# A change to a kernel

A Trainium2 kernel in raw Bass. Each change is traced through the code before it is run; then its result is given, and at the end why.

## The inputs

The reference program's inputs, by name, type and shape:

~~~text
x: float32 [16, 112, 256]
ctx_1024: float32 [16, 375, 256]
L0_xattn_w_q: float32 [256, 256]
L0_xattn_b_q: float32 [256]
L0_xattn_w_kv: float32 [256, 512]
L0_xattn_b_kv: float32 [512]
L0_xattn_w_out: float32 [256, 256]
L0_xattn_b_out: float32 [256]
L0_ffn_gW1: float32 [256, 256]
L0_ffn_gb1: float32 [256]
L0_ffn_gW2: float32 [8, 256]
L0_ffn_gb2: float32 [8]
L0_ffn_eW1: float32 [8, 1024, 256]
L0_ffn_eb1: float32 [8, 1024]
L0_ffn_eW2: float32 [8, 256, 1024]
L0_ffn_eb2: float32 [8, 256]
~~~

## The kernel

This version passes the check below. Parts that the changes do not touch are left out, as marked.

~~~python
from contextlib import ExitStack
import concourse.bass as bass
from concourse import mybir
F32 = mybir.dt.float32
F32R = mybir.dt.float32r
BF16 = mybir.dt.bfloat16
I32 = mybir.dt.int32
ALU = mybir.AluOpType
ACT = mybir.ActivationFunctionType
AX_X = mybir.AxisListType.X
P = 128
B, NQ, C = 16, 112, 256
NKV = 375
KVE = NKV + 1
KVP = 384
CH = KVP // P
CHROWS = [P, P, NKV - 2 * P]
H, D = 16, 16
HH = H // 2
HQ = H // 4
SCALE = float(D) ** -0.5
EPS = 1e-5
MAGIC = 0x5EF759DF
ROOT_STEPS = 3
ROOTS = 3
ROOT_OPS = 1 + 4 * ROOT_STEPS
T = B * NQ
TT = T // P
PAT = NQ // 16
DFF, E = 1024, 8
IT = C // P
OT = DFF // P
GB = 4
NG = B // GB
GW = GB * NQ
VW = 2 * D
GCOLS = DFF + C + E
QROWS = 6 * D
SROWS = QROWS + 2
class Batch:
    def __init__(self, c, i=None):
        self.c, self.i = c, i
    def __add__(self, n):
        return Batch(self.c + n, self.i)
    @property
    def exists(self):
        return self.i is not None or 0 <= self.c < B
    def exists_from(self, first):
        return self.exists and (self.i is not None or self.c >= first)
    @property
    def slot(self):
        return self.c % 2
    def times(self, per, more=0, of=B):
        if self.i is None:
            return min(per * self.c + more, per * of)
        return self.i * (2 * per) + (per * self.c + more)
    def uses(self, per):
        if self.i is None:
            return per * (self.c // 2 + 1)
        return self.i * per + per * (self.c // 2 + 1)
FIRST_STEP, LOOP_STEP, LOOPS, LAST_STEP = -1, 2, 5, 17
EARLY = FIRST_STEP + 3
def steps(eng, step):
    for s in range(FIRST_STEP, LOOP_STEP):
        step(Batch(s))
    with eng.Fori(0, LOOPS) as i:
        for s in range(LOOP_STEP, LOOP_STEP + 2):
            step(Batch(s, i))
    for s in range(LOOP_STEP + 2 * LOOPS, LAST_STEP + 1):
        step(Batch(s))
def need(eng, sem, value):
    if isinstance(value, int) and value <= 0:
        return
    eng.wait_ge(sem, value)
def build(nc, x, ctx_t, wq, wk, wv, wo, bo, gw1, small, gb2, w1, eb, w2, out):
    with ExitStack() as stack:
        def psum(name, shape, dt=F32):
            return stack.enter_context(nc.psum_tensor(name, shape, dt))
        def sem(name):
            return stack.enter_context(nc.semaphore(name))
        def size(shape, dt):
            n = 2 if dt == BF16 else 4
            for d in shape[1:]:
                n *= d
            return n
        class Region:
            def __init__(self, start, end):
                self.at, self.end = start, end
            def take(self, name, shape, dt):
                t = nc.alloc_sbuf_tensor_at(name, shape, dt, offset=self.at)
                self.at += (size(shape, dt) + 31) // 32 * 32
                assert self.at <= self.end, (name, self.at, self.end)
                return t
        start = (nc.sbuf_base + 31) // 32 * 32
        RAW = 2 * IT * 512 * 4
        W1B = 2 * 2 * IT * 512 * 4
        XTB = 2 * IT * T * 4
# ... lines 98 to 150 left out
        x_all = main.take("x_all", [NQ, B, C], F32)
        q_parts = nc.alloc_sbuf_tensor_at("q_parts", [P, NG, 3, GB, 2, NQ], BF16, offset=main.at)
        probs = main.take("probs", [P, 4, CH, HQ * NQ], F32)
        v_ones = main.take("v_ones", [P, 2, CH, H, VW], F32)
        q_stack = main.take("q_stack", [P, 2, H * NQ], BF16)
        k_stack = main.take("k_stack", [P, 2, H, KVP], BF16)
# ... lines 157 to 164 left out
        g_relu = gate.take("g_relu", [P, 2, GW], F32)
        h_sums = gate.take("h_sums", [P, 2, NG, NQ], F32)
        h_sum = gate.take("h_sum", [P, 2, NQ], F32)
        eb_sb = gate.take("eb_sb", [E, GCOLS], F32)
        pre = Region(at_w1, at_main)
        xq = pre.take("xq", [NQ, 2, GB, C], F32)
        xqt_high = pre.take("xqt_high", [P, 2, IT, GW], F32R)
        xqt_low = pre.take("xqt_low", [P, 2, IT, GW], F32R)
        q_f32 = pre.take("q_f32", [P, 2, GB, 2, NQ], F32)
        q_rest = pre.take("q_rest", [P, GB, 2, NQ], F32)
        q_stats = pre.take("q_stats", [NQ, B, 6], F32)
        minus_ones = pre.take("minus_ones", [P, 2 * 2 * H * KVP // P], BF16)
        WQ, WK, WV, WO, GW1 = range(5)
        k_dram = nc.dram_tensor("k_dram", [2, 3, D, H * KVP], BF16, kind="Internal").ap()
        q_dram = nc.dram_tensor("q_dram", [B, 3, D, H * NQ], BF16, kind="Internal").ap()
        xmid_dram = nc.dram_tensor("xmid_dram", [T, C], F32, kind="Internal").ap()
        gate_dram = nc.dram_tensor("gate_dram", [2 * NQ, GCOLS], F32, kind="Internal").ap()
# ... lines 182 to 189 left out
        ps_xt = banks[:, 7, C:C + 2 * NQ]
        x_loaded = [sem(f"x_loaded{g}") for g in range(NG)]
        w_loaded = [sem(f"w_loaded{n}") for n in range(5)]
        small_loaded, late_loaded = sem("small_loaded"), sem("late_loaded")
# ... lines 194 to 203 left out
        q_first_stored = sem("q_first_stored")
        q_stored = [sem(f"q_stored{g}") for g in range(NG)]
        c_loaded = [sem("c_loaded0"), sem("c_loaded1")]
        c_high_done, c_low_done = sem("c_high_done"), sem("c_low_done")
# ... lines 208 to 234 left out
        def three(pe, out_ap, left, right, tiles, stop_last=True):
            n = 0
            for a, b in ((0, 0), (0, 1), (1, 0)):
                for k in range(tiles):
                    last = pe.matmul(out_ap, left(a, k), right(b, k), start=(n == 0), stop=(n == 3 * tiles - 1))
                    n += 1
            return last
        def queries_stored(eng, g):
            if g == 0:
                eng.wait_ge(q_first_stored, 16)
            eng.wait_ge(q_stored[g], 16 * (GB - 1 if g == 0 else GB))
        L1N = 2 * E
        L2P = E // 2
        L2C = OT // 2
        NB1 = 7
        GATE_STEP = B - 1
        ROW_PARTS = [(DFF, GCOLS), (0, 512), (512, DFF)]
        ROW_BANKS = [7, 6, 7]
        def row_part(p, n):
            start, end = ROW_PARTS[n]
            return b1_rows[:, p, start:end] if end <= DFF else gates[:, p, :]
        block = stack.enter_context(nc.Block())
        @block.sync
        def _(sp):
            def load_x(g):
                sp.dma_start(x_all[:, GB * g:GB * g + GB, :],
                             x[GB * g:GB * g + GB].rearrange("b q c -> q b c")).then_inc(x_loaded[g], 16)
            def load_w(n, w):
                sp.dma_start(w_f32[:, n], w).then_inc(w_loaded[n], 16)
            def load_context(b):
                if not b.exists:
                    return
                need(sp, c_high_done, b.times(1, -1))
                need(sp, c_low_done, b.times(1, -1))
                dram = ctx_t[:, b.times(1), :, :] if b.i is None else ctx_t[:, bass.ds(b.times(1), 1), :, :]
                sp.dma_start(c_raw[:, b.slot, :, 0:NKV], dram).then_inc(c_loaded[b.slot], 16)
            def load_queries(b, h):
                if b.i is None and b.c < NG:
                    if b.c == 0:
                        sp.wait_ge(q_first_stored, 16)
                    else:
                        for g in range(b.c if b.c > 1 else 0, b.c + 1):
                            queries_stored(sp, g)
                need(sp, sc_mm, b.times(12, -24 + 6 * (h + 1)))
                cols = slice(h * HH * NQ, (h + 1) * HH * NQ)
                q = q_dram[b.times(1)] if b.i is None else q_dram[bass.ds(b.times(1), 1)].rearrange("a p d t -> (a p) d t")
                for row, part, reps in ((0, 0, 3), (3 * D, 1, 2), (5 * D, 2, 1)):
                    src = q[part:part + 1, :, cols].to_broadcast([reps, D, HH * NQ])
                    sp.dma_start(q_stack[row:row + reps * D, b.slot, cols], src).then_inc(stack_loaded[b.slot][h], 16)
            def load_keys(b, h):
                need(sp, k_stored, b.times(16, 16))
                need(sp, sc_mm, b.times(12, -24 + 6 * (h + 1)))
                k = k_dram[b.slot]
                for row, parts in ((0, 3), (3 * D, 2), (5 * D, 1)):
                    sp.dma_start(
                        k_stack[row:row + parts * D, b.slot, h * HH:(h + 1) * HH, :].rearrange("p h t -> p (h t)"),
                        k[0:parts, :, h * HH * KVP:(h + 1) * HH * KVP].rearrange("p d t -> (p d) t"),
                    ).then_inc(stack_loaded[b.slot][h], 16)
            def load_maxima(b, h):
                need(sp, max_copied, b.times(2, h + 1))
                sp.dma_start(q_stack[QROWS:SROWS, b.slot, h * HH * NQ:(h + 1) * HH * NQ],
                             max_rows[:, h, :]).then_inc(max_loaded[h], 16)
            def store_keys(b):
                for h in range(2):
                    need(sp, stack_loaded[b.slot][h], b.uses(96) + -96)
                need(sp, k3_done, b.times(1, 1))
                sp.dma_start(k_dram[b.slot].rearrange("p d (h t) -> (d h) p t", h=HH),
                             k_parts[:].rearrange("p k m t -> p k (m t)")).then_inc(k_stored, 16)
            def store_queries(g, batches, stored):
                sp.wait_ge(q3_done, g + 1)
                for j in batches:
                    sp.dma_start(q_dram[GB * g + j].rearrange("p d (h t) -> (d h) p t", h=HH),
                                 q_parts[:, g, :, j].rearrange("p k m t -> p k (m t)")).then_inc(stored, 16)
            load_x(0)
            load_w(WQ, wq)
            load_x(1)
            sp.wait_ge(pad_set, 1)
            load_context(Batch(0))
            load_w(WK, wk)
            load_x(2)
            load_x(3)
            sp.dma_start(small_sb[:], small).then_inc(small_loaded, 16)
            load_context(Batch(1))
            load_w(WV, wv)
            sp.wait_ge(minus_set, 1)
            sp.dma_start(k_stack[QROWS:SROWS].rearrange("p s h t -> p (s h t)"), minus_ones[:]).then_inc(stack_set, 16)
            load_w(WO, wo)
            sp.dma_start(bo_row[:], bo.to_broadcast([NQ, C])).then_inc(late_loaded, 16)
            sp.dma_start(gb2_sb[:], gb2).then_inc(late_loaded, 16)
            load_w(GW1, gw1)
            load_context(Batch(2))
            store_queries(0, range(1), q_first_stored)
            store_keys(Batch(0))
            for h in range(2):
                load_queries(Batch(0), h)
                load_keys(Batch(0), h)
            store_queries(0, range(1, GB), q_stored[0])
            for g in range(1, NG):
                store_queries(g, range(GB), q_stored[g])
            def step(s):
                if (s + -2).exists:
                    b = s + -2
                    need(sp, xmid_done, b.times(1, 1))
                    dst = xmid_dram.rearrange("(b q) c -> b q c", q=NQ)
                    dst = dst[b.times(1)] if b.i is None else dst[bass.ds(b.times(1), 1)].rearrange("a q c -> (a q) c")
                    sp.dma_start(dst, x_mid[:, b.slot, :]).then_inc(xmid_stored[b.slot], 16)
                b = s + 1
                if b.exists_from(1):
                    load_queries(b, 1)
                    load_keys(b, 1)
                if s.exists:
                    load_maxima(s, 1)
                load_context(s + 4)
                b = s + 2
                if b.exists:
                    store_keys(b)
                    load_queries(b, 0)
                if (s + 1).exists:
                    load_maxima(s + 1, 0)
                if b.exists:
                    load_keys(b, 0)
                if s.i is None and s.c == GATE_STEP:
                    sp.wait_ge(c_low_done, B)
                    sp.wait_ge(v_mm, CH * B)
                    sp.wait_ge(ident_set, 3)
                    sp.dma_start(eb_sb[:, 0:DFF + C], eb).then_inc(eb_loaded, 16)
                    sp.dma_start(eb_sb[:, DFF + C:GCOLS], ident_e[:]).then_inc(eb_loaded, 16)
                if s.i is None and s.c == 1:
                    for n in range(2):
                        sp.dma_start(w_raw[:, n], w1[n]).then_inc(raw_loaded[n], 16)
            steps(sp, step)
            def load_raw(freed, slot, src):
                sp.wait_ge(wl_done, freed)
                sp.dma_start(w_raw[:, slot], src).then_inc(raw_loaded[slot], 16)
            for n in range(2):
                load_raw(n + 1, n, w1[2 + n])
            for n, (start, end) in enumerate(ROW_PARTS):
                sp.wait_ge(g_row_done, n + 1)
                sp.dma_start(gate_dram.rearrange("(k q) c -> q k c", k=2)[:, :, start:end],
                             row_part(0, n)[0:NQ].unsqueeze(1).to_broadcast([NQ, 2, end - start])).then_inc(g_stored[n], 16)
            for n, (start, end) in enumerate(ROW_PARTS):
                if n == 1:
                    continue
                sp.wait_ge(g_stored[n], 16)
                if n == 0:
                    sp.wait_ge(g_stored[1], 16)
                for p in range(1, PAT):
                    for k in range(n, 2) if n == 0 else (2,):
                        start, end = ROW_PARTS[k]
                        sp.dma_start(row_part(p, k), gate_dram[16 * p:16 * p + P, start:end])\
# ... lines 385 to 401 left out
        def _(pool):
# ... lines 403 to 429 left out
            def key_rest(b):
                need(pool, k_evac, b.times(2, 2))
                pool.tensor_tensor(k_rest[:], k_f32[:], k_parts[:, 0, :, 0:KVE], ALU.subtract).then_inc(kr_done, 1)
            def key_third(b):
                need(pool, k2_done, b.times(1, 1))
                pool.tensor_tensor(k_parts[:, 2, :, 0:KVE], k_rest[:], k_parts[:, 1, :, 0:KVE], ALU.subtract)\
                    .then_inc(k3_done, 1)
            def context_low(b):
                need(pool, c_high_done, b.times(1, 1))
                pool.tensor_tensor(c_low[:, b.slot], c_raw[:, b.slot], c_high[:, b.slot], ALU.subtract)\
                    .then_inc(c_low_done, 1)
            def query_rest(g):
                pool.wait_ge(q_evac, 2 * (g + 1))
                need(pool, q3_done, g)
                pool.tensor_tensor(q_rest[:], q_f32[:, g % 2], q_parts[:, g, 0], ALU.subtract).then_inc(qr_done, 1)
            def low_part(r, slot, dst):
                pool.wait_ge(wh_done, r)
                pool.tensor_tensor(dst(1), w_raw[:, slot], dst(0), ALU.subtract).then_inc(wl_done, 1)
            pool.wait_ge(bits_halved, 1)
            inverse_root(0, GB, 0)
            context_low(Batch(0))
            pool.wait_ge(bits_halved, 2)
            inverse_root(GB, 2 * GB, ROOT_OPS)
            pool.wait_ge(bits_halved, 3)
            inverse_root(2 * GB, B, 2 * ROOT_OPS)
            context_low(Batch(1))
            key_rest(Batch(0))
            query_rest(0)
            key_third(Batch(0))
            for g in range(1, NG):
                query_rest(g)
            def step(s):
                b = s + 2
                if b.exists_from(1):
                    key_rest(b)
                    key_third(b)
                b = s + -1
                if b.exists:
                    if b.i is None and b.c == 0:
                        pool.wait_ge(bias_done, 1)
                    need(pool, xmid_done, b.times(1, 0))
                    src = x_all[:, b.times(1), :] if b.i is None else x_all[:, bass.ds(b.times(1), 1), :]
                    pool.tensor_tensor(x_bias[:], src, bias_row[:], ALU.add).then_inc(xb_done, 1)
                b = s + 3
                if b.exists_from(EARLY):
                    context_low(b)
                b = s + -1
                if b.exists:
                    need(pool, bits_halved, b.times(1, 1) + ROOTS)
                    inverse_root(0, 1, b.times(ROOT_OPS) + ROOT_OPS * ROOTS)
                if s.i is None and 0 <= s.c - GATE_STEP < 2:
                    n = s.c - GATE_STEP
                    low_part(n + 1, n, lambda part: w1_parts[:, n, part])
            steps(pool, step)
            def first_low(e):
                for s in range(2):
                    low_part(e * 2 + s + 1, s, lambda part: w1_parts[:, s, part])
# ... lines 487 to 498 left out
                    low_part(ep * L2C + (L1N + c + 1), c % 2,
                             lambda part: w2_parts[:, bass.ds(ep % 2, 1), c, part].rearrange("p s a n -> p (s a) n"))
        @block.scalar
        def _(act):
            def weight_high(n):
                act.wait_ge(w_loaded[n], 16)
                act.activation(w_high[:, n], w_f32[:, n], ACT.Copy).then_inc(w_high_done, 1)
            def query_high(g):
                act.wait_ge(q_tr, g + 1)
                need(act, q_mm, 2 * (g - 1))
                act.activation(xqt_high[:, g % 2], ps_qt[g % 2][:, :, 0:GW], ACT.Copy).then_inc(q_xhigh, 1)
            def query_evac(g, m):
                if m == 0:
                    need(act, qr_done, g - 1)
                act.wait_ge(q_mm, 2 * g + m + 1)
                ps = ps_q[:, m, 0:GW].rearrange("p (b t) -> p b t", b=GB)
                act.activation(q_f32[:, g % 2, :, m, :], ps, ACT.Identity, bias=bq_sb[:, m:m + 1])
                act.activation(q_parts[:, g, 0, :, m, :], ps, ACT.Identity, bias=bq_sb[:, m:m + 1])\
                    .then_inc(q_evac, 1)
            def context_high(b):
                need(act, c_loaded[b.slot], b.uses(16))
                need(act, v_mm, b.times(3, -3))
                act.activation(c_high[:, b.slot], c_raw[:, b.slot], ACT.Copy).then_inc(c_high_done, 1)
            def exp(b, u):
                if not b.exists:
                    return
                if b.i is None and (b.c, u) == (0, 0):
                    for g in range(NG):
                        queries_stored(act, g)
                need(act, sc_mm, b.times(12, u + 1))
                need(act, pv_mm, b.times(4, -4 + u // CH + 1))
                act.activation(probs[:, u // CH, u % CH], ps_sc[:, u % 2, 0:HQ * NQ], ACT.Exp,
                               scale=SCALE).then_inc(exp_done, 1)
            def key_evac(b, m):
                key_copy(b, m)
                key_first(b, m)
            def key_copy(b, m):
                if b.exists:
                    need(act, k_mm, b.times(2, m + 1))
                    need(act, kr_done, b.times(1, 0))
                    act.activation(k_f32[:, m, :], ps_w[:, 0:KVE], ACT.Identity, bias=bk_sb[:, m:m + 1])
            def key_first(b, m):
                if b.exists:
                    need(act, k_stored, b.times(16))
                    act.activation(k_parts[:, 0, m, 0:KVE], ps_w[:, 0:KVE], ACT.Identity, bias=bk_sb[:, m:m + 1])\
                        .then_inc(k_evac, 1)
            def value_evac(b, c, chunks):
                if b.exists:
                    n = CHROWS[c + chunks - 1]
                    need(act, v_mm, b.times(3, c + chunks))
                    need(act, pv_mm, b.times(4, -4))
                    if c + chunks == CH:
                        need(act, xt_mm, b.times(1, -2))
                    act.activation(v_ones[0:n, b.slot, c:c + chunks, :, 0:D],
                                   ps_w[0:n, 0:chunks * C].rearrange("p (c h d) -> p c h d", c=chunks, h=H), ACT.Copy)\
                        .then_inc(v_evac, 1)
            def max_copy(b, h):
                if b.exists:
                    need(act, max_tr, b.times(2, h + 1))
                    need(act, max_loaded[h], b.times(16))
                    act.activation(max_rows[:, h, :], ps_max_t, ACT.Copy).then_inc(max_copied, 1)
            def high_part(loaded, slot, dst):
                act.wait_ge(raw_loaded[slot], loaded)
                act.activation(dst, w_raw[:, slot], ACT.Copy).then_inc(wh_done, 1)
            def gate_hidden(g):
                for m in range(2):
                    n = 2 * g + m
                    act.wait_ge(g_mm, n + 1)
                    need(act, g_part, n - 1)
                    act.activation(g_relu[:, m, :], banks[:, n % 4, 0:GW], ACT.Relu, bias=gb1_sb[:, m:m + 1])\
                        .then_inc(g_relu_done, 1)
            def step(s):
                old, last, nxt, new = s + -2, s + -1, s + 1, s + 3
                exp(s, 0)
                max_copy(s, 1)
                if last.exists:
                    need(act, pv_mm, last.times(4, 4))
                    need(act, o_tr, last.times(1))
                    act.activation(o_full[:], ps_o[:, 0:4 * NQ], ACT.Copy).then_inc(o_copied, 1)
                if nxt.exists_from(1):
                    value_evac(nxt, 0, 2)
                exp(s, 1)
                exp(s, 2)
                if nxt.exists_from(1):
                    value_evac(nxt, 2, 1)
                if old.exists:
                    need(act, xt_mm, old.times(1, 1))
                    at = old.times(NQ)
                    dst = xt_parts[:, 0, :, at:at + NQ] if old.i is None else xt_parts[:, 0, :, bass.ds(at, NQ)]
                    act.activation(dst, ps_xt.rearrange("p (a t) -> p a t", a=2), ACT.Copy)\
                        .then_inc(xt_high_done, 1)
                exp(s, 3)
                exp(s, 4)
                exp(s, 5)
                if new.exists_from(EARLY):
                    context_high(new)
                if last.exists:
                    need(act, ot_mm, last.times(1, 1))
                    act.activation(ot_high[:], ps_w[:, 0:2 * NQ].rearrange("p (a t) -> p a t", a=2), ACT.Copy)\
                        .then_inc(ot_high_done, 1)
                exp(s, 6)
                max_copy(nxt, 0)
                exp(s, 7)
                exp(s, 8)
                key_copy(new, 0)
                exp(s, 9)
                key_first(new, 0)
                exp(s, 10)
                exp(s, 11)
                key_evac(new, 1)
                if s.i is None and s.c >= GATE_STEP:
                    n = s.c - GATE_STEP
                    if n < 2:
                        high_part(16, n, w1_parts[:, n, 0])
                    gate_hidden(n)
            act.wait_ge(pad_set, 1)
            weight_high(WQ)
            context_high(Batch(0))
            weight_high(WK)
            context_high(Batch(1))
            weight_high(WV)
            query_high(0)
            act.wait_ge(small_loaded, 16)
            for m in range(2):
                key_evac(Batch(0), m)
                query_evac(0, m)
            query_high(1)
            query_high(2)
            value_evac(Batch(0), 0, 2)
            value_evac(Batch(0), 2, 1)
            for g in range(1, NG):
                for m in range(2):
                    query_evac(g, m)
# ... lines 632 to 635 left out
            for m in range(2):
                key_evac(Batch(1), m)
            steps(act, step)
            gate_hidden(NG - 1)
            act.wait_ge(g_gate_mm, 1)
            act.wait_ge(late_loaded, 16 * 2)
# ... lines 642 to 651 left out
            def second_high(pair, c):
                if pair == 0 and c >= 2:
                    act.wait_ge(z1_mm, TT * (L1N - 3 + c))
                high_part(16 * (E + 2 * pair + c // 2 + 1), c % 2, w2_parts[:, pair, c, 0])
            for c in range(L2C - 1):
                second_high(0, c)
            for t in range(TT):
# ... lines 659 to 661 left out
                if t == 1:
                    second_high(0, L2C - 1)
                if t % 2 == 1 and 1 < t < 2 * L2C + 2:
                    second_high(1, t // 2 - 1)
            with act.Fori(2, L2P) as ep:
# ... lines 667 to 671 left out
        def _(dve):
            def halve_bits(start, end, aggregated, count):
                value, of = aggregated
                n = slice(start, end)
                dve.wait_ge(of, value)
                dve.tensor_scalar(half_var[:, n], mean_var[:, n, 1], EPS, 0.5, ALU.add, ALU.mult)\
                    .then_inc(eps_added, 1)
                dve.wait_ge(eps_added, count)
                dve.tensor_scalar(half_bits[:, n], half_var[:, n].bitcast(I32), 1, None,
                                  ALU.logical_shift_right).then_inc(bits_halved, 1)
            def query_stats(groups):
                for g in groups:
                    dve.wait_ge(x_loaded[g], 16)
                    for b in range(GB * g, GB * g + GB):
                        dve.bn_stats(q_stats[:, b, :], x_all[:, b, :]).then_inc(q_stat, 1)
                for b in range(GB * groups[0], GB * groups[-1] + GB):
                    dve.wait_ge(q_stat, b + 1)
                    dve.bn_aggr(mean_var[:, b, :], q_stats[:, b, :]).then_inc(q_aggr, 1)
                halve_bits(GB * groups[0], GB * groups[-1] + GB, (GB * groups[-1] + GB, q_aggr), groups[0] + 1)
            def query_norm(g):
                dve.wait_ge(root_done, ROOT_OPS * min(g + 1, ROOTS))
                need(dve, q_tr, g - 1)
                for j in range(GB):
                    b = GB * g + j
                    dve.tensor_scalar(xq[:, g % 2, j, :], x_all[:, b, :], mean_var[:, b, 0:1],
                                      rstd[:, b:b + 1], ALU.subtract, ALU.mult).then_inc(q_norm, 1)
            def query_low(g):
                dve.wait_ge(q_xhigh, g + 1)
                need(dve, q_mm, 2 * (g - 1))
                dve.tensor_tensor(xqt_low[:, g % 2], ps_qt[g % 2][:, :, 0:GW], xqt_high[:, g % 2], ALU.subtract)\
                    .then_inc(q_xlow, 1)
            def query_parts(g):
                dve.wait_ge(qr_done, g + 1)
                dve.tensor_copy(q_parts[:, g, 1], q_rest[:]).then_inc(q2_done, 1)
                dve.wait_ge(q2_done, g + 1)
                dve.tensor_tensor(q_parts[:, g, 2], q_rest[:], q_parts[:, g, 1], ALU.subtract)\
                    .then_inc(q3_done, 1)
            def weight_low(n):
                dve.wait_ge(w_high_done, n + 1)
                dve.tensor_tensor(w_low[:, n], w_f32[:, n], w_high[:, n], ALU.subtract).then_inc(w_low_done[n], 1)
            def key_second(b):
                need(dve, kr_done, b.times(1, 1))
                dve.tensor_copy(k_parts[:, 1, :, 0:KVE], k_rest[:]).then_inc(k2_done, 1)
            def reduce_max(b, k):
                if b.exists:
                    need(dve, max_mm, b.times(8, k + 1))
                    dve.tensor_reduce(maxima[:, b.slot, 2 * k:2 * k + 2], ps_max[k % 2][0:NQ, :, 0:NKV], AX_X, ALU.max)\
                        .then_inc(max_red, 1)
            def max_first(b, h):
                if b.exists:
                    need(dve, max_red, b.times(8, 4 * h + 4))
                    need(dve, max_tr, b.times(2, h - 1))
                    dve.tensor_copy(max_parts[:, h, 0, :], maxima[:, b.slot, HH * h:HH * h + HH]).then_inc(m1_done, 1)
            def max_second(b, h):
                if b.exists:
                    need(dve, m1_done, b.times(2, h + 1))
                    dve.tensor_tensor(max_parts[:, h, 1, :], maxima[:, b.slot, HH * h:HH * h + HH],
                                      max_parts[:, h, 0, :], ALU.subtract).then_inc(m2_done, 1)
            def gate_sums(g):
                for m in range(2):
                    dve.wait_ge(g_relu_done, 2 * g + m + 1)
                    dve.tensor_reduce(h_sums[:, m, g, :], g_relu[:, m, :].rearrange("p (b t) -> p t b", b=GB),
                                      AX_X, ALU.add).then_inc(g_part, 1)
            def step(s):
                old, last, nxt, new = s + -2, s + -1, s + 1, s + 2
                max_first(s, 1)
                max_second(s, 1)
                if old.exists:
                    need(dve, root_done, old.times(ROOT_OPS, ROOT_OPS) + ROOT_OPS * ROOTS)
                    dve.tensor_scalar(x_norm[:], x_mid[:, old.slot, :], mean_var[:, 0, 0:1], rstd[:, 0:1],
                                      ALU.subtract, ALU.mult).then_inc(xn_done, 1)
                if new.exists_from(1):
                    key_second(new)
                reduce_max(nxt, 0)
                reduce_max(nxt, 1)
                if last.exists:
                    need(dve, o_tr, last.times(1, 1))
                    sums = ps_o[0:NQ, :].rearrange("p (h w) -> p h w", w=VW)
                    dve.reciprocal(recip[:], sums[:, :, D]).then_inc(recip_done, 1)
                    need(dve, recip_done, last.times(1, 1))
                    dve.tensor_tensor(o_norm[:], sums[:, :, 0:D], recip[:].unsqueeze(2).to_broadcast([NQ, H, D]),
                                      ALU.mult).then_inc(o_normed, 1)
                if old.exists:
                    need(dve, xt_high_done, old.times(1, 1))
                    at = old.times(NQ)
                    cols = slice(at, at + NQ) if old.i is None else bass.ds(at, NQ)
                    dve.tensor_tensor(xt_parts[:, 1, :, cols], ps_xt.rearrange("p (a t) -> p a t", a=2),
                                      xt_parts[:, 0, :, cols], ALU.subtract).then_inc(xt_low_done, 1)
                reduce_max(nxt, 2)
                reduce_max(nxt, 3)
                max_first(nxt, 0)
                max_second(nxt, 0)
                if last.exists:
                    need(dve, ot_high_done, last.times(1, 1))
                    dve.tensor_tensor(ot_low[:], ps_w[:, 0:2 * NQ].rearrange("p (a t) -> p a t", a=2), ot_high[:],
                                      ALU.subtract).then_inc(ot_low_done, 1)
                reduce_max(nxt, 4)
                if last.exists:
                    need(dve, out_mm, last.times(1, 1))
                    need(dve, xb_done, last.times(1, 1))
                    need(dve, xmid_stored[last.slot], last.uses(16) + -16)
                    dve.tensor_tensor(x_mid[:, last.slot, :], ps_w[0:NQ, 0:C], x_bias[:], ALU.add).then_inc(xmid_done, 1)
                if last.exists:
                    need(dve, xmid_done, last.times(1, 1))
                    need(dve, xn_done, last.times(1))
                    dve.bn_stats(stats[:], x_mid[:, last.slot, :]).then_inc(stat_done, 1)
                    need(dve, stat_done, last.times(1, 1))
                reduce_max(nxt, 5)
                if last.exists:
                    dve.bn_aggr(mean_var[:, 0, :], stats[:]).then_inc(aggr_done, 1)
                    halve_bits(0, 1, (last.times(1, 1), aggr_done), last.times(1, 1) + ROOTS)
                reduce_max(nxt, 6)
                reduce_max(nxt, 7)
                if s.i is None and s.c >= GATE_STEP:
                    gate_sums(s.c - GATE_STEP)
            dve.wait_ge(ones_set, 1)
            query_stats([0])
            weight_low(WQ)
            query_stats([1])
            query_norm(0)
            weight_low(WK)
            query_stats([2, 3])
            query_low(0)
            weight_low(WV)
            for g in range(1, NG):
                query_norm(g)
                if g == 2:
                    key_second(Batch(0))
            query_low(1)
            query_parts(0)
            query_low(2)
            query_low(3)
            query_parts(1)
            dve.wait_ge(small_loaded, 16)
            dve.wait_ge(late_loaded, 16 * 2)
            dve.tensor_copy(bv_wide[:], bv_sb.unsqueeze(2).to_broadcast([P, 2, NQ])).then_inc(bv_wide_done, 1)
            weight_low(WO)
            weight_low(GW1)
            query_parts(2)
            dve.wait_ge(bias_mm, 1)
            dve.tensor_tensor(bias_row[:], ps_o[0:NQ, 0:C], bo_row[:], ALU.add).then_inc(bias_done, 1)
            query_parts(3)
            steps(dve, step)
            gate_sums(NG - 1)
            dve.wait_ge(g_part, 2 * NG)
            dve.tensor_reduce(h_sum[:], h_sums[:].rearrange("p m g t -> p m t g"), AX_X, ALU.add).then_inc(g_sum, 1)
            def add_first(e, s, t, base):
                dve.wait_ge(z1_mm, e * (2 * TT) + (s * TT + t + 1))
                gate_col = gates[:, t % PAT, C + e:C + e + 1] if isinstance(e, int) else \
                    gates[:, t % PAT, bass.ds(e + C, 1)]
                dve.scalar_tensor_tensor(out=acc[:, t, 512 * s:512 * s + 512], in0=banks[:, t % NB1, :],
                                         scalar=gate_col, in1=base[:, 512 * s:512 * s + 512],
                                         op0=ALU.mult, op1=ALU.add).then_inc(acc_done, 1)
            dve.wait_ge(g_row_done, 2)
            for s in range(2):
                for t in range(TT):
                    if 0 < t < PAT:
                        dve.wait_ge(rows_loaded[s][t], 32 if s == 0 else 16)
                    if (s, t) == (1, 0):
                        dve.wait_ge(g_row_done, 3)
                    add_first(0, s, t, b1_rows[:, t % PAT, :])
            with dve.Fori(1, E) as e:
                for s in range(2):
                    for t in range(TT):
                        add_first(e, s, t, acc[:, t, :])
            def add_second(ep, t):
                dve.wait_ge(z2_mm, ep * TT + (t + 1))
                for k in range(2):
                    gate_col = gates[:, t % PAT, C + 2 * ep + k:C + 2 * ep + k + 1] if isinstance(ep, int) else \
                        gates[:, t % PAT, bass.ds(ep * 2 + (C + k), 1)]
                    if k == 1:
                        dve.wait_ge(y_done, ep * (2 * TT) + (2 * t + 1))
                    dve.scalar_tensor_tensor(out=y[:, t, :], in0=banks[:, t % 2, C * k:C * k + C], scalar=gate_col,
                                             in1=y[:, t, :], op0=ALU.mult, op1=ALU.add).then_inc(y_done, 1)
            def hidden_low(t):
                dve.wait_ge(h_high_done, t + 1)
                ps = banks[:, 2 + 2 * (t % 2):4 + 2 * (t % 2), :].rearrange("p k n -> p (k n)")
                dve.scalar_tensor_tensor(out=h_low[:, t].rearrange("p k n -> p (k n)"), in0=ps, scalar=0.0,
                                         in1=h_high[:, t].rearrange("p k n -> p (k n)"),
                                         op0=ALU.max, op1=ALU.subtract).then_inc(h_low_done, 1)
# ... lines 852 to 861 left out
        def _(pe):
            pe.wait_ge(ident_set, 3)
            xqt, w_part = (xqt_high, xqt_low), (w_high, w_low)
            def query_transpose(g):
                pe.wait_ge(q_norm, GB * (g + 1))
                need(pe, q_xlow, g - 1)
                for j in range(GB):
                    for k in range(IT):
                        last = pe.transpose(ps_qt[g % 2][:, k, j * NQ:(j + 1) * NQ], xq[:, g % 2, j, P * k:P * k + P],
                                            ident[0:NQ, 0:NQ])
                last.then_inc(q_tr, 1)
            def query_project(g, m):
                pe.wait_ge(q_xlow, g + 1)
                need(pe, q_evac, 2 * g + m - 1)
                three(pe, ps_q[:, m, 0:GW], lambda a, k: w_part[a][:, WQ, k, P * m:P * m + P],
                      lambda a, k: xqt[a][:, g % 2, k, :], IT).then_inc(q_mm, 1)
            c_part = (c_high, c_low)
            def key_project(b, m):
                if not b.exists:
                    return
                if m == 0:
                    need(pe, c_low_done, b.times(1, 1))
                    need(pe, xmid_done, b.times(1, -3))
                    if b.i is None and b.c < 4:
                        need(pe, v_evac, 2 if b.c == 1 else b.times(2, -2))
                else:
                    need(pe, k_evac, b.times(2, 1))
                three(pe, ps_w[:, 0:KVE], lambda a, k: w_part[a][:, WK, k, P * m:P * m + P],
                      lambda a, k: c_part[a][:, b.slot, k, :], IT).then_inc(k_mm, 1)
            def value_project(b, c):
                if not b.exists:
                    return
                n = CHROWS[c]
                if c == 0:
                    need(pe, k_evac, b.times(2, 2 if b.i is None and b.c == 0 else 4))
                    if b.i is None:
                        need(pe, xmid_done, b.times(1, -2))
                elif c == 2:
                    need(pe, v_evac, b.times(2, 1))
                three(pe, ps_w[0:n, (c % 2) * C:(c % 2 + 1) * C], lambda a, k: c_part[a][:, b.slot, k, P * c:P * c + n],
                      lambda a, k: w_part[a][:, WV, k, :], IT).then_inc(v_mm, 1)
            def max_scores(b, k):
                if not b.exists:
                    return
                if k % 4 == 0:
                    need(pe, stack_loaded[b.slot][k // 4], b.uses(96))
                need(pe, max_red, b.times(8, k - 1))
                if k == 1:
                    need(pe, max_copied, b.times(2))
                if k == 5:
                    need(pe, max_copied, b.times(2, 1))
                for n in range(2):
                    h = 2 * k + n
                    last = pe.matmul(ps_max[k % 2][0:NQ, n, 0:NKV], q_stack[0:QROWS, b.slot, h * NQ:(h + 1) * NQ],
                                     k_stack[0:QROWS, b.slot, h, 0:NKV], start=True, stop=True)
                last.then_inc(max_mm, 1)
            def max_transpose(b, h):
                if not b.exists:
                    return
                need(pe, m2_done, b.times(2, h + 1))
                need(pe, max_red, b.times(8, 8 if h else 4))
                pe.transpose(ps_max_t, max_parts[:, h].rearrange("p a h -> p (a h)"), ident_b[0:NQ, 0:NQ])\
                    .then_inc(max_tr, 1)
            def scores(b, u):
                if not b.exists:
                    return
                quarter, c = u // CH, u % CH
                if u % (2 * CH) == 0:
                    need(pe, max_loaded[u // (2 * CH)], b.times(16, 16))
                need(pe, exp_done, b.times(12, u - 1))
                for n in range(HQ):
                    head = HQ * quarter + n
                    last = pe.matmul(ps_sc[:, u % 2, n * NQ:(n + 1) * NQ],
                                     k_stack[0:SROWS, b.slot, head, P * c:P * c + P],
                                     q_stack[0:SROWS, b.slot, head * NQ:(head + 1) * NQ], start=True, stop=True)
                last.then_inc(sc_mm, 1)
            def weigh_values(b, quarter):
                if not b.exists:
                    return
                need(pe, exp_done, b.times(12, CH * (quarter + 1)))
                if quarter == 0:
                    need(pe, v_evac, b.times(2, 2))
                    need(pe, o_normed, b.times(1))
                    if b.i is None and b.c == 0:
                        pe.wait_ge(bias_done, 1)
                for c in range(CH):
                    n = CHROWS[c]
                    for g in range(HQ):
                        last = pe.matmul(ps_o[VW * g:VW * g + VW, quarter * NQ:(quarter + 1) * NQ],
                                         v_ones[0:n, b.slot, c, HQ * quarter + g, :],
                                         probs[0:n, quarter, c, g * NQ:(g + 1) * NQ],
                                         start=(c == 0), stop=(c == CH - 1))
                last.then_inc(pv_mm, 1)
            def output_transpose(b):
                if not b.exists:
                    return
                need(pe, o_copied, b.times(1, 1))
                for hb in range(4):
                    last = pe.transpose(ps_o[0:NQ, P * hb:P * hb + P], o_full[:, hb * NQ:(hb + 1) * NQ], ident[:])
                last.then_inc(o_tr, 1)
            def output_back(b):
                if not b.exists:
                    return
                need(pe, o_normed, b.times(1, 1))
                need(pe, v_evac, b.times(2, 6))
                need(pe, xt_low_done, b.times(1))
                for k in range(IT):
                    last = pe.transpose(ps_w[:, k * NQ:(k + 1) * NQ],
                                        o_norm[:, HH * k:HH * k + HH, :].rearrange("p h d -> p (h d)"),
                                        ident[0:NQ, 0:NQ])
                last.then_inc(ot_mm, 1)
            def output_project(b):
                if not b.exists:
                    return
                need(pe, ot_low_done, b.times(1, 1))
                ot = (ot_high, ot_low)
                three(pe, ps_w[0:NQ, 0:C], lambda a, k: ot[a][:, k, :], lambda a, k: w_part[a][:, WO, k, :], IT)\
                    .then_inc(out_mm, 1)
            def token_transpose(b):
                if not b.exists:
                    return
                need(pe, xn_done, b.times(1, 1))
                for k in range(IT):
                    last = pe.transpose(ps_xt[:, k * NQ:(k + 1) * NQ], x_norm[:, P * k:P * k + P], ident[0:NQ, 0:NQ])
                last.then_inc(xt_mm, 1)
            def gate_hidden(g):
                for m in range(2):
                    n = 2 * g + m
                    pe.wait_ge(xt_low_done, GB * (g + 1))
                    need(pe, g_relu_done, n - 3)
                    three(pe, banks[:, n % 4, 0:GW], lambda a, k: w_part[a][:, GW1, k, P * m:P * m + P],
                          lambda a, k: xt_parts[:, a, k, GW * g:GW * g + GW], IT).then_inc(g_mm, 1)
            def step(s):
                old, last, nxt, new = s + -2, s + -1, s + 1, s + 3
                scores(s, 0)
                weigh_values(last, 3)
                max_transpose(s, 1)
                max_scores(nxt, 0)
                if nxt.exists_from(1):
                    value_project(nxt, 0)
                    value_project(nxt, 1)
                scores(s, 1)
                max_scores(nxt, 1)
                scores(s, 2)
                output_transpose(last)
                if nxt.exists_from(1):
                    value_project(nxt, 2)
                token_transpose(old)
                scores(s, 3)
                max_scores(nxt, 2)
                scores(s, 4)
                max_scores(nxt, 3)
                scores(s, 5)
                weigh_values(s, 0)
                max_scores(nxt, 4)
                output_back(last)
                scores(s, 6)
                weigh_values(s, 1)
                max_transpose(nxt, 0)
                scores(s, 7)
                output_project(last)
                max_scores(nxt, 5)
                scores(s, 8)
                max_scores(nxt, 6)
                key_project(new, 0)
                scores(s, 9)
                weigh_values(s, 2)
                scores(s, 10)
                max_scores(nxt, 7)
                scores(s, 11)
                key_project(new, 1)
                if s.i is None and s.c >= GATE_STEP:
                    gate_hidden(s.c - GATE_STEP)
            query_transpose(0)
            pe.wait_ge(w_low_done[WK], 1)
            for m in range(2):
                key_project(Batch(0), m)
                if m == 0:
                    pe.wait_ge(w_low_done[WQ], 1)
                query_project(0, m)
            query_transpose(1)
            query_transpose(2)
            pe.wait_ge(w_low_done[WV], 1)
            pe.wait_ge(ones_set, 2)
            for c in range(CH):
                value_project(Batch(0), c)
            for g in range(1, NG):
                for m in range(2):
                    query_project(g, m)
                if g == 1:
                    query_transpose(3)
                if g == 2:
                    pe.wait_ge(bv_wide_done, 1)
                    for k in range(IT):
                        last = pe.matmul(ps_o[0:NQ, 0:C], bv_wide[:, k, :], w_f32[:, WO, k, :],
                                         start=(k == 0), stop=(k == 1))
                    last.then_inc(bias_mm, 1)
            for m in range(2):
                key_project(Batch(1), m)
            pe.wait_ge(stack_set, 16)
            pe.wait_ge(q_evac, 2 * NG)
            for n in (WO, GW1):
                pe.wait_ge(w_low_done[n], 1)
            steps(pe, step)
            def first_layer(e, s, t, first):
                if t == 0:
                    pe.wait_ge(wl_done, e * 2 + (s + 1))
                if not (first and s * TT + t < NB1):
                    pe.wait_ge(acc_done, e * (2 * TT) + (s * TT + t - NB1 + 1))
                three(pe, banks[:, t % NB1, :], lambda a, k: xt_parts[:, a, k, P * t:P * t + P],
                      lambda a, k: w1_parts[:, s, a, k, :], IT).then_inc(z1_mm, 1)
            gate_hidden(NG - 1)
            pe.wait_ge(g_relu_done, 2 * NG - 2)
            first_layer(0, 0, 0, True)
            first_layer(0, 0, 1, True)
            pe.wait_ge(g_relu_done, 2 * NG)
            pe.wait_ge(g_sum, 1)
            for k in range(2):
                last = pe.matmul(banks[0:E, 7, 0:NQ], gw2_sb[:, k, :], h_sum[:, k, :], start=(k == 0), stop=(k == 1))
            last.then_inc(g_gate_mm, 1)
            first_layer(0, 0, 2, True)
            pe.wait_ge(g_t_done, 2)
            pe.wait_ge(eb_loaded, 32)
            for n, (start, end) in enumerate(ROW_PARTS):
                need(pe, g_row_done, n - 1)
                pe.matmul(banks[:, ROW_BANKS[n], 0:end - start], gate_t[:], eb_sb[:, start:end], start=True, stop=True)\
# ... lines 1088 to 1100 left out
            def hidden_transpose(t):
                pe.wait_ge(acc_done, 2 * TT * (E - 1) + TT + t + 1)
                if t < 2:
                    pe.wait_ge(acc_done, 2 * TT * E - NB1 + 2 * (t % 2) + 4)
                else:
                    pe.wait_ge(h_low_done, t - 1)
                for k in range(OT):
                    last = pe.transpose(banks[:, 2 + 2 * (t % 2) + k // 4, P * (k % 4):P * (k % 4) + P],
                                        acc[:, t, P * k:P * k + P], ident[:])
                last.then_inc(h_tr, 1)
            h_part = (h_high, h_low)
            def second_layer(ep, slot, t, first):
                if first:
                    pe.wait_ge(h_low_done, t + 1)
                if not (first and t < 2):
                    pe.wait_ge(y_done, ep * (2 * TT) + 2 * (t - 1))
                n = 0
# ... lines 1118 to 1135 left out
def kernel(x, ctx_1024, L0_xattn_w_q, L0_xattn_b_q, L0_xattn_w_kv, L0_xattn_b_kv, L0_xattn_w_out, L0_xattn_b_out,
# ... lines 1137 to 1140 left out
    def a(v):
        return np.asarray(v)
    order = np.array([(2 * (p % HH) + m) * D + p // HH for m in range(2) for p in range(P)])
    w_kv, b_kv = a(L0_xattn_w_kv), a(L0_xattn_b_kv)
    def tiles(w):
        return w.reshape(IT, P, -1).transpose(1, 0, 2)
    def halves(v):
        return v.reshape(2, P).T
# ... lines 1149 to 1164 left out
    args = {k: nc.dram_tensor(f"in_{k}", v.shape, mybir.dt.from_np(v.dtype), kind="ExternalInput").ap()
            for k, v in arrays.items()}
    out = nc.dram_tensor("out", (T, C), F32, kind="ExternalOutput").ap()
# ... lines 1168 to 1171 left out
~~~

## The check

Each version is built for the chip and then run in the instruction-level simulator with its race detector on. The run must end, and the outputs must be finite and agree with the reference within bounds. A version can fail by a data race, a semaphore race, a deadlock, NaN or inf, wrong values, a read of memory that it has not written, or a refusal by the build. The simulator fills memory that was never written with NaN and refuses most reads of bytes that still belong to an earlier tile.

## Change 1, to the kernel above

~~~diff
--- before.py
+++ after.py
@@ -329,8 +329,6 @@
                 load_queries(Batch(0), h)
                 load_keys(Batch(0), h)
             store_queries(0, range(1, GB), q_stored[0])
-            for g in range(1, NG):
-                store_queries(g, range(GB), q_stored[g])
             def step(s):
                 if (s + -2).exists:
                     b = s + -2
@@ -345,6 +343,8 @@
                 if s.exists:
                     load_maxima(s, 1)
                 load_context(s + 4)
+                if s.i is None and s.c == FIRST_STEP + 1:
+                    store_queries(3, range(GB), q_stored[3])
                 b = s + 2
                 if b.exists:
                     store_keys(b)
@@ -353,6 +353,9 @@
                     load_maxima(s + 1, 0)
                 if b.exists:
                     load_keys(b, 0)
+                if s.i is None and s.c == FIRST_STEP:
+                    for g in (1, 2):
+                        store_queries(g, range(GB), q_stored[g])
                 if s.i is None and s.c == GATE_STEP:
                     sp.wait_ge(c_low_done, B)
                     sp.wait_ge(v_mm, CH * B)
@@ -522,9 +525,8 @@
             def exp(b, u):
                 if not b.exists:
                     return
-                if b.i is None and (b.c, u) == (0, 0):
-                    for g in range(NG):
-                        queries_stored(act, g)
+                if b.i is None and b.c == 0 and u % CH == 0:
+                    queries_stored(act, u // CH)
                 need(act, sc_mm, b.times(12, u + 1))
                 need(act, pv_mm, b.times(4, -4 + u // CH + 1))
                 act.activation(probs[:, u // CH, u % CH], ps_sc[:, u % 2, 0:HQ * NQ], ACT.Exp,
@@ -742,8 +744,9 @@
                                       ALU.subtract, ALU.mult).then_inc(xn_done, 1)
                 if new.exists_from(1):
                     key_second(new)
-                reduce_max(nxt, 0)
-                reduce_max(nxt, 1)
+                if nxt.exists_from(1):
+                    reduce_max(nxt, 0)
+                    reduce_max(nxt, 1)
                 if last.exists:
                     need(dve, o_tr, last.times(1, 1))
                     sums = ps_o[0:NQ, :].rearrange("p (h w) -> p h w", w=VW)
@@ -810,6 +813,8 @@
             query_parts(2)
             dve.wait_ge(bias_mm, 1)
             dve.tensor_tensor(bias_row[:], ps_o[0:NQ, 0:C], bo_row[:], ALU.add).then_inc(bias_done, 1)
+            reduce_max(Batch(0), 0)
+            reduce_max(Batch(0), 1)
             query_parts(3)
             steps(dve, step)
             gate_sums(NG - 1)
@@ -996,12 +1001,14 @@
                 scores(s, 0)
                 weigh_values(last, 3)
                 max_transpose(s, 1)
-                max_scores(nxt, 0)
+                if nxt.exists_from(1):
+                    max_scores(nxt, 0)
                 if nxt.exists_from(1):
                     value_project(nxt, 0)
                     value_project(nxt, 1)
                 scores(s, 1)
-                max_scores(nxt, 1)
+                if nxt.exists_from(1):
+                    max_scores(nxt, 1)
                 scores(s, 2)
                 output_transpose(last)
                 if nxt.exists_from(1):
@@ -1058,6 +1065,7 @@
                     last.then_inc(bias_mm, 1)
             for m in range(2):
                 key_project(Batch(1), m)
+                max_scores(Batch(0), m)
             pe.wait_ge(stack_set, 16)
             pe.wait_ge(q_evac, 2 * NG)
             for n in (WO, GW1):
~~~

### Trace

1. The diff, hunk by hunk.
- SP prologue: the loop storing query groups 1 to 3 (`q_parts` to `q_dram`, `q_stored[1..3]`) goes.
- SP step: at `s.c == FIRST_STEP + 1` (0) group 3 is stored, after `load_context(s + 4)`.
- SP step: at `s.c == FIRST_STEP` (-1) groups 1 and 2 are stored, after `load_keys(b, 0)`.
- ACT `exp`: the wait on all four groups before the first exp becomes one group per quarter.
- DVE step: `reduce_max(nxt, 0)` and `(nxt, 1)` are skipped for batch 0.
- DVE prologue: those two are issued for batch 0 before `query_parts(3)`.
- PE step: `max_scores(nxt, 0)` and `(nxt, 1)` are skipped for batch 0.
- PE prologue: they follow `key_project(Batch(1), m)`, ahead of the waits on `stack_set` and `q_evac`.

2. `exp` and the overlay. `q_parts` is placed at `main.at` without advancing it, and `probs` is taken next, so both start at the same byte. One group of `q_parts` is 3·4·2·112·2 = 5376 bytes per partition. One quarter of `probs` is 3·4·112·4 = 5376 bytes. Does quarter g then overwrite group g alone? Yes, and u = 0, 3, 6, 9 wait for `queries_stored` of g = 0, 1, 2, 3. Group g's store waits for `q3_done` g + 1, which follows `query_rest(g)` and the two DVE instructions of `query_parts(g)`. The per-quarter wait covers the overlay, provided the stores are issued.

3. PE prologue, order of needs. `max_scores(Batch(0), 0)` waits `stack_loaded[0][0]` ≥ 96: three `load_queries` pieces and three `load_keys` pieces, 6·16 = 96, all issued in the SP prologue that remains. It reads rows 0:QROWS (0 to 95), and the pieces write rows 0-47, 48-79 and 80-95 of both stacks for heads 0 to 7. Rows 96 and 97, guarded by `stack_set`, are not read. For k = 1, `max_copied` is needed at `b.times(2)` = 0, so there is no wait; `max_red` is needed at 0. Operands are written before they are read.

4. Could the earlier PSUM write meet an ACT read in `query_evac`, now that `q_evac` ≥ 8 is waited only afterwards? The assignments of `ps_max`, `ps_q` and `ps_qt` are in omitted lines. `query_project(3, 0)` has already waited `q_xlow` ≥ 4, so every read of `ps_qt` is over on ACT and DVE. For `ps_q`, `max_scores(Batch(0), 1)` follows `key_project(Batch(1), 1)`, which needs `k_evac` ≥ 3, an ACT increment issued after `query_evac(3, 1)`. `max_scores(Batch(0), 0)` has no such wait. Whether it shares a bank with `ps_q` is not printed, so this stays open as an unseen line.

5. DVE prologue. `reduce_max(Batch(0), 0)` waits `max_mm` ≥ 1 and the next one ≥ 2. Does placing them ahead of `query_parts(3)` form a cycle? `max_mm` = 2 needs `k_evac` ≥ 3, so ACT must pass `query_evac(3, 0)`, which needs `qr_done` ≥ 2, met by pool's `query_rest(1)`. That needs `q3_done` ≥ 1 from `query_parts(0)`, already issued. `key_evac(Batch(1), 0)` needs `kr_done` ≥ 1 and `k_stored` ≥ 16; the latter comes from `store_keys(Batch(0))` in the SP prologue. None of this needs `query_parts(3)`. No cycle here.

6. The counts in the steps. Batch 0 still gets `max_mm` 1 to 8 in order k = 0 to 7; the remaining k = 2 to 7 are issued in step -1. For batch 1 and beyond `exists_from(1)` keeps the pairs, and a batch inside the Fori has `i` set and exists. Counters agree.

7. SP, by hand. After the prologue SP has issued group 0 only: batch 0 on `q_first_stored`, batches 1 to 3 on `q_stored[0]` (48). `q_stored[1]`, `[2]` and `[3]` are at 0.
Step s = Batch(-1):
- s + -2 = -3 does not exist.
- s + 1 = Batch(0); `exists_from(1)` is false.
- `load_maxima(s, 1)` is skipped.
- `load_context(Batch(3))` is issued after its waits.
- `FIRST_STEP + 1` is 0, not -1, so group 3 is skipped.
- b = Batch(1): `store_keys(Batch(1))`, then `load_queries(Batch(1), 0)`.

8. Which stores does `load_queries(Batch(1), 0)` wait for? `b.i` is None and `b.c` = 1 < NG = 4. `b.c == 0` is false, so `for g in range(b.c if b.c > 1 else 0, b.c + 1)` runs over range(0, 2), g = 0 and g = 1. For g = 0: `q_first_stored` ≥ 16 and `q_stored[0]` ≥ 48, both met. For g = 1, `queries_stored` does `eng.wait_ge(q_stored[g], 16 * (GB - 1 if g == 0 else GB))`, hence `q_stored[1]` ≥ 64.

9. Who raises `q_stored[1]`? In the printed code only `store_queries(g, range(GB), q_stored[g])` with g = 1, now under `if s.i is None and s.c == FIRST_STEP`. That block stands after `load_queries(b, 0)`, `load_maxima(s + 1, 0)` and `load_keys(b, 0)` of the same step, on the same SP stream. Could the stores be issued past the wait? The Trainium skill's DMA page says a semaphore wait happens on the issuing sequencer before dispatch and DMA engines do not wait themselves; SP stalled at this wait dispatches nothing behind it. The group 1 store lies behind it, so `q_stored[1]` stays at 0 against 64. That the data of batch 1 belongs to group 0 does not help, since the wait names group 1.

10. Group 2, briefly: batch 2 waits g = 2 at s = 0, after the end of step -1, so it would be ordered well. Group 3's store at s = 0 precedes batch 3's load at s = 1. Only group 1 is late.

11. What stops with SP? `load_maxima(Batch(0), 0)` is never issued, so `max_loaded[0]` stays below 16 and `scores(Batch(0), 0)` blocks PE; ACT then waits on `sc_mm`, and the rest follow. This is independent of timing: the wait precedes its only producer on every schedule.

12. Weighing. The certain fault is SP waiting on its own later store in step -1. The unseen PSUM placement of step 4 is at most a possible race, and the natural layout (four `ps_qt` banks under four `ps_max` banks) would close it through `q_xlow`. Forecast: the run should stop in a deadlock with SP at `q_stored[1]` ≥ 64.

Verdict before the run: it deadlocks (chance of passing: 2 in 100).

### Result

The version deadlocked.

~~~text
DeadlockException: Deadlock detected!
simulate(): machine quiescent with 35 timeline(s) still parked — deadlock:
  core 0 I-1330: parked on SemWait { wait: SyncWait { sync_type: semaphore, id: 170, ant_name: Some("sc_mm"), wait_mode: sem_ge_imm, wait_value: Some(1), wait_reg: None }, receive_overhead_ns: 8 }
  core 0 I-168: parked on SemWait { wait: SyncWait { sync_type: semaphore, id: 143, ant_name: Some("q_stored1"), wait_mode: sem_ge_imm, wait_value: Some(64), wait_reg: None }, receive_overhead_ns: 0 }
  core 0 I-2278: parked on SemWait { wait: SyncWait { sync_type: semaphore, id: 162, ant_name: Some("max_mm"), wait_mode: sem_ge_imm, wait_value: Some(9), wait_reg: None }, receive_overhead_ns: 7 }
[cut]
~~~

## Trying a fix

Steps 8 and 9 found it: I-168, parked on `q_stored1` ≥ 64, is SP's group 1 wait in `load_queries(Batch(1), 0)`. The `sc_mm` ≥ 1 and `max_mm` ≥ 9 waits follow. Batch 1 needs only group 0; moving group 1's wait to batch 2 keeps the late stores.

~~~diff
--- before.py
+++ after.py
@@ -274,5 +274,5 @@
                         sp.wait_ge(q_first_stored, 16)
                     else:
-                        for g in range(b.c if b.c > 1 else 0, b.c + 1):
+                        for g in ((0,), (1, 2), (3,))[b.c - 1]:
                             queries_stored(sp, g)
                 need(sp, sc_mm, b.times(12, -24 + 6 * (h + 1)))
~~~

SP can now finish step -1 and issue groups 1 and 2; batch 2 waits for both in step 0, and batch 3 for group 3 in step 1, so all four groups are waited for before the Fori reads batch 4. Group 3's store needs `max_copied` ≥ 2 first, which ACT raises before `exp(s, 9)`. The remaining risk is a fault beyond step 0 or in unseen placement that the deadlock hid; it looks small. Chance of passing: 88 in 100.

The patched version passed the check.

The run confirms that the wait on group 1 was the fault and that no second fault lay behind it in the simulator; the patched version was not run on a chip. The patch cures the fault and keeps every late store. Batch 2 still waits for group 2, although batches 1 to 3 lie in group 0; that wait could move to batch 3. The printed lines show no other place to mend.

## Why change 1 failed

A wait whose only producer stands later in the same instruction stream can never be met. The rule comes from the code's order and the Trainium skill's DMA page: a semaphore wait is held on the issuing sequencer before dispatch. In the first kernel all stores stood in the prologue, ahead of these waits, so even a wait for a group whose data was not read was harmless. A chip would hang too (not run).

The trace in hindsight. The forecast of a deadlock was right, and steps 8 and 9 decided it. Step 11's chain agrees with the other parked waits. Step 4 rested on the omitted assignments of `ps_max`, `ps_q` and `ps_qt`, and step 12's "natural layout" was a guess at them. The early `max_scores` stands unchanged in the patched version, so the simulator finds no race there; that settles nothing about the chip. Step 2's per-quarter overlay wait also passes there.

To carry over. When stores are moved later in an issuing engine's stream, evaluate every wait between the old and new place on that engine, range expressions included, and follow each through the other engines in case it needs the moved store indirectly. A wait may name a group whose data its load does not even read.
